# Second-layer attention: hand-off of the absorbed query PSUM bank from the scalar engine to the vector engine

A Trainium2 kernel in raw Bass, reviewed for correctness before it was run.

## The reference

~~~python
import numpy as np
import jax
import jax.numpy as jnp
def _softmax(x, axis=-1):
    return jax.nn.softmax(x, axis=axis)
def _gelu(x):
    return jax.nn.gelu(x, approximate=True)
def _silu(x):
    return jax.nn.silu(x)
def _sigmoid(x):
    return jax.nn.sigmoid(x)
def _layernorm(x, axis=-1, eps=1e-05):
    m = jnp.mean(x, axis=axis, keepdims=True)
    v = jnp.var(x, axis=axis, keepdims=True)
    return (x - m) / jnp.sqrt(v + eps)
def _scatter_add(tgt, idx, src, axis=0):
    return tgt.at[idx].add(src)
def _segment_sum(src, seg, n):
    return jax.ops.segment_sum(src, seg, n)
kernel_name = 'mk_flamingo_gated_d2_seqx_r8_7550d1'
def setup_inputs(seed: int=0):
    np.random.seed(seed)
    _w = jnp.asarray
    def _rec_inputs():
        import jax
        import jax.numpy as jnp
        _rk = jax.random.key(seed)
        x = 7.22e-05 + 1 * jax.random.normal(jax.random.fold_in(_rk, 1), (32, 100, 256), jnp.float32)
        _lenS = 100 - jax.random.randint(jax.random.fold_in(_rk, 7), (32,), 0, max(1, 100 // 4) + 1, jnp.int32)
        _lenS2 = 1444 - jax.random.randint(jax.random.fold_in(_rk, 8), (32,), 0, max(1, 1444 // 4) + 1, jnp.int32)
        _ctx_512P = jax.random.normal(jax.random.fold_in(_rk, 11), (32, 16, 64), jnp.float32)
        _ctx_512c = jax.random.dirichlet(jax.random.fold_in(_rk, 511), 0.3 * jnp.ones((16,), jnp.float32), (32, 1444))
        _ctx_512t = jnp.einsum('bsk,bkd->bsd', _ctx_512c, _ctx_512P)
        _ctx_512t = _ctx_512t * jax.lax.rsqrt(jnp.mean(jnp.square(_ctx_512t)) + 1e-12) * 0.953939
        ctx_512 = -0.000514642 + 1.00011 * (_ctx_512t + 0.3 * jax.random.normal(jax.random.fold_in(_rk, 611), (32, 1444, 64), jnp.float32))
        _g = jax.random.normal(jax.random.fold_in(_rk, 9001), (2, 2), jnp.float32)
        _g = jnp.sign(_g) * jnp.maximum(jnp.abs(_g), 1.0) + (_g == 0) * 1.0
        g_xattn = _g[0]
        g_ffn = _g[1]
        return (x, ctx_512, g_xattn, g_ffn)
    x, ctx_512, g_xattn, g_ffn = _rec_inputs()
    def _L0_xattn_setup():
        import jax, jax.numpy as jnp
        import numpy as np
        B, S, H, NH, L = (2, 256, 256, 16, 64)
        HD = H // NH
        key = jax.random.key(seed)
        k1, k2, k3, k4, k5 = jax.random.split(key, 5)
        scale = 0.02
        return {'q': jax.random.normal(k1, (B, S, H), dtype=jnp.float32), 'latent_kv': jax.random.normal(k2, (B, S, L), dtype=jnp.float32), 'Wq': jax.random.normal(k3, (H, H), dtype=jnp.float32) * scale, 'Wkv_expand': jax.random.normal(k4, (2 * H, L), dtype=jnp.float32) * scale, 'Wout': jax.random.normal(k5, (H, H), dtype=jnp.float32) * scale}
    _L0_xattn_all = _L0_xattn_setup()
    _L0_xattn_in = {k: v for k, v in _L0_xattn_all.items() if k in ('Wq', 'Wkv_expand', 'Wout')}
    del _L0_xattn_all
    def _L0_ffn_setup():
        import jax, jax.numpy as jnp
        import numpy as np
        HIDDEN = 256
        INTER = 176
        N_EXPERTS = 8
        TOP_K = 2
        BSZ, SEQ = (1, 256)
        key = jax.random.key(seed)
        k1, k2, k3, k4, k5 = jax.random.split(key, 5)
        scale_h = 1.0 / np.sqrt(HIDDEN)
        scale_i = 1.0 / np.sqrt(INTER)
        return {'hidden_states': jax.random.normal(k1, (BSZ, SEQ, HIDDEN), dtype=jnp.float32), 'router_w': jax.random.uniform(k2, (N_EXPERTS, HIDDEN), jnp.float32, -scale_h, scale_h), 'w_gate': jax.random.uniform(k3, (N_EXPERTS, INTER, HIDDEN), jnp.float32, -scale_h, scale_h), 'w_up': jax.random.uniform(k4, (N_EXPERTS, INTER, HIDDEN), jnp.float32, -scale_h, scale_h), 'w_down': jax.random.uniform(k5, (N_EXPERTS, HIDDEN, INTER), jnp.float32, -scale_i, scale_i)}
    _L0_ffn_all = _L0_ffn_setup()
    _L0_ffn_in = {k: v for k, v in _L0_ffn_all.items() if k in ('router_w', 'w_gate', 'w_up', 'w_down')}
    del _L0_ffn_all
    def _L1_xattn_setup():
        import jax, jax.numpy as jnp
        import numpy as np
        B, S, L = (2, 128, 128)
        DIM_Q, H, K, D_C, D_CQ, R = (256, 16, 128, 64, 192, 64)
        def _rope_tables(length, dim):
            inv = 1.0 / 10000.0 ** (jnp.arange(0, dim, 2, dtype=jnp.float32) / dim)
            f = jnp.arange(length, dtype=jnp.float32)[:, None] * inv[None, :]
            sin = jnp.repeat(jnp.sin(f), 2, axis=-1)
            cos = jnp.repeat(jnp.cos(f), 2, axis=-1)
            return (sin, cos)
        def _rotate_half(x):
            half = x.shape[-1] // 2
            return jnp.concatenate([-x[..., half:], x[..., :half]], axis=-1)
        def _apply_rope(x, sin, cos):
            return x * cos + _rotate_half(x) * sin
        key = jax.random.key(seed)
        ks = jax.random.split(key, 8)
        return {'hidden_q': jax.random.normal(ks[0], (B, S, DIM_Q), jnp.float32), 'kv_c': jax.random.normal(ks[1], (B, L, D_C), jnp.float32), 'Wq': jax.random.normal(ks[2], (H * K, DIM_Q), jnp.float32) / np.sqrt(DIM_Q).astype(np.float32), 'w_kc_q': jax.random.normal(ks[3], (H, K, D_CQ), jnp.float32) / np.sqrt(K).astype(np.float32), 'w_kc_kv': jax.random.normal(ks[4], (H, K, D_C), jnp.float32) / np.sqrt(K).astype(np.float32), 'W_qr': jax.random.normal(ks[5], (H, D_CQ, R), jnp.float32) / np.float32(np.sqrt(D_CQ) * np.sqrt(R)), 'W_kr': jax.random.normal(ks[6], (H, D_C, R), jnp.float32) / np.sqrt(D_C).astype(np.float32), 'Wo': jax.random.normal(ks[7], (DIM_Q, H * K), jnp.float32) / np.sqrt(H * K).astype(np.float32)}
    _L1_xattn_all = _L1_xattn_setup()
    _L1_xattn_in = {k: v for k, v in _L1_xattn_all.items() if k in ('Wq', 'w_kc_q', 'w_kc_kv', 'W_qr', 'W_kr', 'Wo')}
    del _L1_xattn_all
    def _L1_ffn_setup():
        import jax, jax.numpy as jnp
        import numpy as np
        B, S, D, F = (4, 256, 256, 1024)
        EPS = 1e-05
        def activation_quant(x):
            scale = 127.0 / jnp.clip(jnp.max(jnp.abs(x), axis=-1, keepdims=True), EPS, None)
            return jnp.clip(jnp.round(x * scale), -128.0, 127.0) / scale
        def weight_quant(w):
            scale = 1.0 / jnp.clip(jnp.mean(jnp.abs(w)), EPS, None)
            return jnp.clip(jnp.round(w * scale), -1.0, 1.0) / scale
        def bitlinear(x, w, b):
            xq = activation_quant(x)
            wq = weight_quant(w)
            return jnp.einsum('bsd,fd->bsf', xq, wq) + b
        def layernorm(x, gamma, beta):
            mu = jnp.mean(x, axis=-1, keepdims=True)
            var = jnp.var(x, axis=-1, keepdims=True)
            return (x - mu) * jax.lax.rsqrt(var + EPS) * gamma + beta
        key = jax.random.key(seed)
        ks = jax.random.split(key, 7)
        return {'x': jax.random.normal(ks[0], (B, S, D), dtype=jnp.float32), 'w1': jax.random.normal(ks[1], (F, D), dtype=jnp.float32) * D ** (-0.5), 'b1': jax.random.normal(ks[2], (F,), dtype=jnp.float32) * 0.01, 'gamma': jnp.ones((F,), dtype=jnp.float32), 'beta': jnp.zeros((F,), dtype=jnp.float32), 'w2': jax.random.normal(ks[3], (D, F), dtype=jnp.float32) * F ** (-0.5), 'b2': jax.random.normal(ks[4], (D,), dtype=jnp.float32) * 0.01}
    _L1_ffn_all = _L1_ffn_setup()
    _L1_ffn_in = {k: v for k, v in _L1_ffn_all.items() if k in ('w1', 'b1', 'gamma', 'beta', 'w2', 'b2')}
    del _L1_ffn_all
    return {'x': x, 'ctx_512': ctx_512, 'g_xattn': g_xattn, 'g_ffn': g_ffn, 'L0_xattn_Wq': _L0_xattn_in['Wq'], 'L0_xattn_Wkv_expand': _L0_xattn_in['Wkv_expand'], 'L0_xattn_Wout': _L0_xattn_in['Wout'], 'L0_ffn_router_w': _L0_ffn_in['router_w'], 'L0_ffn_w_gate': _L0_ffn_in['w_gate'], 'L0_ffn_w_up': _L0_ffn_in['w_up'], 'L0_ffn_w_down': _L0_ffn_in['w_down'], 'L1_xattn_Wq': _L1_xattn_in['Wq'], 'L1_xattn_w_kc_q': _L1_xattn_in['w_kc_q'], 'L1_xattn_w_kc_kv': _L1_xattn_in['w_kc_kv'], 'L1_xattn_W_qr': _L1_xattn_in['W_qr'], 'L1_xattn_W_kr': _L1_xattn_in['W_kr'], 'L1_xattn_Wo': _L1_xattn_in['Wo'], 'L1_ffn_w1': _L1_ffn_in['w1'], 'L1_ffn_b1': _L1_ffn_in['b1'], 'L1_ffn_gamma': _L1_ffn_in['gamma'], 'L1_ffn_beta': _L1_ffn_in['beta'], 'L1_ffn_w2': _L1_ffn_in['w2'], 'L1_ffn_b2': _L1_ffn_in['b2']}
def reference(x, ctx_512, g_xattn, g_ffn, L0_xattn_Wq, L0_xattn_Wkv_expand, L0_xattn_Wout, L0_ffn_router_w, L0_ffn_w_gate, L0_ffn_w_up, L0_ffn_w_down, L1_xattn_Wq, L1_xattn_w_kc_q, L1_xattn_w_kc_kv, L1_xattn_W_qr, L1_xattn_W_kr, L1_xattn_Wo, L1_ffn_w1, L1_ffn_b1, L1_ffn_gamma, L1_ffn_beta, L1_ffn_w2, L1_ffn_b2):
    import jax
    import jax.numpy as jnp
    def _L0_xattn_ref(q, latent_kv, Wq, Wkv_expand, Wout):
        import jax, jax.numpy as jnp
        import numpy as np
        B, S, H, NH, L = (2, 256, 256, 16, 64)
        HD = H // NH
        b, sq, _ = q.shape
        sk = latent_kv.shape[1]
        qp = q @ Wq.T
        kv = latent_kv @ Wkv_expand.T
        k, v = jnp.split(kv, 2, axis=-1)
        qh = qp.reshape(b, sq, NH, HD).transpose(0, 2, 1, 3)
        kh = k.reshape(b, sk, NH, HD).transpose(0, 2, 1, 3)
        vh = v.reshape(b, sk, NH, HD).transpose(0, 2, 1, 3)
        inv_sqrt_d = 1.0 / jnp.sqrt(jnp.float32(HD))
        scores = jnp.einsum('bhqd,bhkd->bhqk', qh, kh) * inv_sqrt_d
        causal = jnp.tril(jnp.ones((sq, sk), dtype=bool))
        scores = jnp.where(causal, scores, jnp.finfo(scores.dtype).min)
        attn = jax.nn.softmax(scores, axis=-1)
        out = jnp.einsum('bhqk,bhkd->bhqd', attn, vh)
        out = out.transpose(0, 2, 1, 3).reshape(b, sq, H)
        return out @ Wout.T
    def _L0_ffn_ref(hidden_states, router_w, w_gate, w_up, w_down):
        import jax, jax.numpy as jnp
        import numpy as np
        HIDDEN = 256
        INTER = 176
        N_EXPERTS = 8
        TOP_K = 2
        BSZ, SEQ = (1, 256)
        B, S, H = hidden_states.shape
        x = hidden_states.reshape(-1, H)
        T = x.shape[0]
        logits = jnp.einsum('th,eh->te', x.astype(jnp.float32), router_w.astype(jnp.float32))
        probs = jax.nn.softmax(logits, axis=-1)
        scores, topk_idx = jax.lax.top_k(probs, TOP_K)
        topk_w = scores / (jnp.sum(scores, axis=-1, keepdims=True) + 1e-20)
        g = jnp.einsum('th,eih->tei', x, w_gate)
        u = jnp.einsum('th,eih->tei', x, w_up)
        act = jax.nn.silu(g) * u
        y = jnp.einsum('tei,ehi->teh', act, w_down)
        comb = jnp.zeros((T, N_EXPERTS), x.dtype).at[jnp.arange(T)[:, None], topk_idx].set(topk_w.astype(x.dtype))
        out = jnp.einsum('te,teh->th', comb, y)
        return out.reshape(B, S, H)
    def _L1_xattn_ref(hidden_q, kv_c, Wq, w_kc_q, w_kc_kv, W_qr, W_kr, Wo):
        import jax, jax.numpy as jnp
        import numpy as np
        B, S, L = (2, 128, 128)
        DIM_Q, H, K, D_C, D_CQ, R = (256, 16, 128, 64, 192, 64)
        def _rope_tables(length, dim):
            inv = 1.0 / 10000.0 ** (jnp.arange(0, dim, 2, dtype=jnp.float32) / dim)
            f = jnp.arange(length, dtype=jnp.float32)[:, None] * inv[None, :]
            sin = jnp.repeat(jnp.sin(f), 2, axis=-1)
            cos = jnp.repeat(jnp.cos(f), 2, axis=-1)
            return (sin, cos)
        def _rotate_half(x):
            half = x.shape[-1] // 2
            return jnp.concatenate([-x[..., half:], x[..., :half]], axis=-1)
        def _apply_rope(x, sin, cos):
            return x * cos + _rotate_half(x) * sin
        Bv, Sv, _ = hidden_q.shape
        _, Lv, _ = kv_c.shape
        q_hk = (hidden_q @ Wq.T).reshape(Bv, Sv, H, K)
        q_big = jnp.einsum('bshk,hkq->bshq', q_hk, w_kc_q)
        sin_q, cos_q = _rope_tables(Sv, D_CQ)
        q_big = _apply_rope(q_big, sin_q[None, :, None, :], cos_q[None, :, None, :])
        sin_k, cos_k = _rope_tables(Lv, D_C)
        kv_r = _apply_rope(kv_c, sin_k[None], cos_k[None])
        q_r = jnp.einsum('bshq,hqr->bhsr', q_big, W_qr)
        k_r = jnp.einsum('bld,hdr->bhlr', kv_r, W_kr)
        scores = jnp.einsum('bhsr,bhlr->bhsl', q_r, k_r)
        attn = jax.nn.softmax(scores, axis=-1)
        ctx_c = jnp.einsum('bhsl,bld->bhsd', attn, kv_r)
        ctx_lat = jnp.einsum('bhsd,hkd->bhsk', ctx_c, w_kc_kv)
        ctx = ctx_lat.transpose(0, 2, 1, 3).reshape(Bv, Sv, H * K)
        return ctx @ Wo.T
    def _L1_ffn_ref(x, w1, b1, gamma, beta, w2, b2):
        import jax, jax.numpy as jnp
        import numpy as np
        B, S, D, F = (4, 256, 256, 1024)
        EPS = 1e-05
        def activation_quant(x):
            scale = 127.0 / jnp.clip(jnp.max(jnp.abs(x), axis=-1, keepdims=True), EPS, None)
            return jnp.clip(jnp.round(x * scale), -128.0, 127.0) / scale
        def weight_quant(w):
            scale = 1.0 / jnp.clip(jnp.mean(jnp.abs(w)), EPS, None)
            return jnp.clip(jnp.round(w * scale), -1.0, 1.0) / scale
        def bitlinear(x, w, b):
            xq = activation_quant(x)
            wq = weight_quant(w)
            return jnp.einsum('bsd,fd->bsf', xq, wq) + b
        def layernorm(x, gamma, beta):
            mu = jnp.mean(x, axis=-1, keepdims=True)
            var = jnp.var(x, axis=-1, keepdims=True)
            return (x - mu) * jax.lax.rsqrt(var + EPS) * gamma + beta
        h = bitlinear(x, w1, b1)
        h = jax.nn.gelu(h, approximate=False)
        h = layernorm(h, gamma, beta)
        return bitlinear(h, w2, b2)
    x = x + jnp.tanh(g_xattn[0]) * _L0_xattn_ref(_layernorm(x, axis=-1), ctx_512, L0_xattn_Wq, L0_xattn_Wkv_expand, L0_xattn_Wout)
    x = x + jnp.tanh(g_ffn[0]) * _L0_ffn_ref(_layernorm(x, axis=-1), L0_ffn_router_w, L0_ffn_w_gate, L0_ffn_w_up, L0_ffn_w_down)
    x = x + jnp.tanh(g_xattn[1]) * _L1_xattn_ref(_layernorm(x, axis=-1), ctx_512, L1_xattn_Wq, L1_xattn_w_kc_q, L1_xattn_w_kc_kv, L1_xattn_W_qr, L1_xattn_W_kr, L1_xattn_Wo)
    x = x + jnp.tanh(g_ffn[1]) * _L1_ffn_ref(_layernorm(x, axis=-1), L1_ffn_w1, L1_ffn_b1, L1_ffn_gamma, L1_ffn_beta, L1_ffn_w2, L1_ffn_b2)
    return x
_drawn_inputs = setup_inputs
def setup_inputs(seed=0):
    import zlib
    import numpy as np
    out = dict(_drawn_inputs(seed))
    spreads = {'g_ffn': (-1.0, 0.2), 'L1_ffn_gamma': (1.0, 0.2), 'L1_ffn_beta': (0.0, 0.1)}
    factors = {'L0_xattn_Wq': 50.435, 'L1_ffn_b1': 4.82, 'L1_ffn_b2': 8.0}
    for name, (base, spread) in spreads.items():
        noise = np.random.default_rng([zlib.crc32(name.encode()), seed]).standard_normal(out[name].shape)
        drawn = base * np.exp(spread * noise) if base else spread * noise
        out[name] = jnp.asarray(drawn.astype(out[name].dtype))
    for name, factor in factors.items():
        out[name] = (out[name] * factor).astype(out[name].dtype)
    return out
~~~

## The kernel before

This version failed with a data race:

~~~text
PsumBankConflict: PSUM bank conflict (core 0): DVE READ(c_o_ps) and the earlier Activation READ(c_o_ps) both use PSUM bank 4, partitions 0-31, and nothing orders them: the earlier instruction is Activation instruction #500 and engine DVE is only synchronized with Activation instructions through #499. Two engines may not access one 2048-byte PSUM bank within the same 32-partition quadrant at the same time, reads included and whether or not their bytes overlap (here partitions 0-63 on Activation and 0-63 on DVE): the bank is one single-ported RAM per partition and the hardware does not arbitrate. On trn2 the NEFF runs to completion and NRT reports TRAINIUM_NC_ERROR_TYPE_PSUM_COLLISION (NRT_EXEC_COMPLETED_WITH_ERR, code 1004), a colliding read can return corrupted data and a colliding Activation or DVE write is mostly dropped; measured for every pairing of a PE write, an Activation read or write and a DVE read or write in one block, clean across quadrants and across banks. Order the two with a semaphore wait, or put them on different banks. (neuron-cc's scheduler fences such pairs, in a pass concourse does not run; Tile serializes the accesses to each PSUM bank.)
Prior Instruction I-6100 : ACT Activation out=[dt.float32r@c_q1_set+409600:[[6400, 64], [1600, 4], [1, 100]]] in=[dt.float32@c_o_ps_set+512:[[1024, 64], [1, 400]], 0, 1, 0] func=ActivationFunctionType.Copy  update:S[c_q1_ready]++1
[cut]
~~~

Parts that the change does not touch are left out, as marked.

~~~python
from contextlib import ExitStack
import concourse.bass as bass
from concourse import mybir
F32 = mybir.dt.float32
F32R = mybir.dt.float32r
BF16 = mybir.dt.bfloat16
U32 = mybir.dt.uint32
ALU = mybir.AluOpType
ACT = mybir.ActivationFunctionType
AX = mybir.AxisListType
B, S, D = 32, 100, 256
LK, DL = 1444, 64
G = 4
NG = B // G
T = G * S
KT = D // 128
H = 16
HD = D // H
E, I = 8, 176
RAW = E * I * KT
IT = E * I // 128
HK, CQ, R = 128, 192, 64
HALF = CQ // 2
NT = 12
KP = 121
CH = 2
CQS = H * S // CH
QT = [128] * 6 + [32]
F = 1024
EPS = 1e-5
PRIMED = 1
ROUND = 12582912.0
# ... lines 33 to 61 left out
def phase_l0_attention(nc, outer, sem, io, m):
    NQ = 4
    counters = []
    with ExitStack() as ctx:
        sb = lambda n, s, d=F32: ctx.enter_context(nc.sbuf_tensor(n, s, d))
        ps = lambda n, s, d=F32: ctx.enter_context(nc.psum_tensor(n, s, d))
# ... lines 68 to 108 left out
        NLOAD = 7
        NW = 11
        BESIDE_MM, BESIDE_OUT = ((0, 1, 2), (3,), (4,), (5, 6)), ((0, 1, 2), (3,), (), (4, 5, 6))
        ND = 9
# ... lines 113 to 391 left out
def phase_moe(nc, outer, sem, io, m):
    counters = []
    with ExitStack() as ctx:
        sb = lambda n, s, d=F32: ctx.enter_context(nc.sbuf_tensor(n, s, d))
        ps = lambda n, s, d=F32: ctx.enter_context(nc.psum_tensor(n, s, d))
# ... lines 397 to 399 left out
        RING = 4
# ... lines 401 to 433 left out
        NW = 4
        NR = 11 + 4 * G
        LN_AT = 4
# ... lines 437 to 674 left out
def phase_l1_weights(nc, outer, sem, io, m):
    with ExitStack() as ctx:
        sb = lambda n, s, d=F32: ctx.enter_context(nc.sbuf_tensor(n, s, d))
        ps = lambda n, s, d=F32: ctx.enter_context(nc.psum_tensor(n, s, d))
# ... lines 679 to 735 left out
def phase_l1_attention(nc, outer, sem, io, m):
    NQT = len(QT)
    NU = G * CH * NT
    LAG = 2
    CT = CH * NT
    HEADS = [2 * i for i in range(H // 2)] + [2 * i + 1 for i in range(H // 2)]
    VW = DL + 2
    with ExitStack() as ctx:
        counters = []
        sb = lambda n, s, d=F32: ctx.enter_context(nc.sbuf_tensor(n, s, d))
        ps = lambda n, s, d=F32: ctx.enter_context(nc.psum_tensor(n, s, d))
# ... lines 747 to 775 left out
        wide_ready, roped, rot_ready = count("c_wide_ready"), count("c_roped"), count("c_rot_ready")
        q_ps_ready, q1_ready, q2_ready = count("c_q_ps_ready"), count("c_q1_ready"), count("c_q2_ready")
        kv_loaded, kv_roped, kva_ready = sem("c_kv_loaded"), count("c_kv_roped"), count("c_kva_ready")
        vh_ready, v_ready = count("c_vh_ready"), count("c_v_ready")
        kt_ready, k1_hi, k1_ready, k2_ready = count("c_kt_ready"), count("c_k1_hi"), count("c_k1_ready"), count("c_k2_ready")
        maxs_ready, mneg_ready, row_ready, row_copied = count("c_maxs_ready"), count("c_mneg_ready"), count("c_row_ready"), count("c_row_copied")
        s_ready, exp_ready, ph_ready, pl_ready = count("c_s_ready"), count("c_exp_ready"), count("c_ph_ready"), count("c_pl_ready")
        pv_done, on_ready, rden_ready, ct_ready = count("c_pv_done"), count("c_on_ready"), count("c_rden_ready"), count("c_ct_ready")
        den_loaded, rdb_row, rdb_loaded = sem("c_den_loaded"), sem("c_rdb_row"), sem("c_rdb_loaded")
        f_ready, x_added = count("c_f_ready"), count("c_x_added")
        parts = ((0, 0), (0, 1), (1, 0))
        def beside_head(i):
            todo = []
            if i == 3:
                todo.append(("keys", 0))
            if i == 6:
                todo.append(("project", -1))
            if 9 <= i < 9 + NQT:
                todo.append(("max", 0, 0, i - 9))
            return todo
        LATER, NEXT = (0, 1, 2, 4, 5, 6, 7), (13, 14, 16, 17, 18, 20, 21)
        def beside_tile(j, c, r):
            at, todo = c * NT + r, []
            if at in LATER:
                todo.append(("max", j, 1, LATER.index(at)))
            if at == 8 and j > 0:
                todo.append(("project", j - 1))
            if at == 9:
                todo.append(("row", j, 1))
            if j + 1 < G:
                if at == 11:
                    todo.append(("keys", j + 1))
                if at in NEXT:
                    todo.append(("max", j + 1, 0, NEXT.index(at)))
                if at == 22:
                    todo.append(("row", j + 1, 0))
            elif at == 17:
                todo.append(("rows",))
            return todo
        def tiles():
            for u in range(NU):
                yield u, u // CT, u // NT % CH, u % NT
        with nc.Block() as block:
            @block.sync
            def _(sp):
                for c in counters:
                    sp.sem_inc(c, PRIMED)
                def load_rows(g):
                    sp.dma_start(xa[:], io["spill"][:, bass.ds(g * G * D, G * D)].rearrange("s (b d) -> s b d", b=G)).then_inc(xa_loaded, 16)
                def load_residual(b, j):
                    sp.dma_start(xr[:, j, :], io["spill"][:, bass.ds(b * D, D)]).then_inc(xr_loaded, 16)
                def load_keys(b):
                    src = io["ctx_512"][bass.ds(b, 1)].rearrange("b l d -> (b l) d")
                    main = src[0:NT * 120].rearrange("(p r) d -> p r d", r=NT)
                    sp.dma_start(kv[0:120], main).then_inc(kv_loaded, 16)
                    sp.dma_start(kv[120:121, 0:4, :], src[1440:1444].unsqueeze(0)).then_inc(kv_loaded, 16)
                    sp.dma_start(kv[120:121, 4:NT, :], src[1432:1440].unsqueeze(0)).then_inc(kv_loaded, 16)
                def spread_denominators(ch):
                    sp.wait_ge(on_ready, PRIMED + (ch + 1) * 2)
                    sp.dma_start(den[:], onum[DL:DL + 1, :].rearrange("o (p f) -> o p f", p=S)).then_inc(den_loaded, 16)
                    sp.wait_ge(rden_ready, PRIMED + ch + 1)
                    sp.dma_start(io["den"].rearrange("(p f) -> p f", p=S), rden[:]).then_inc(rdb_row, 16)
                    sp.wait_ge(rdb_row, 16 * (ch + 1))
                    sp.wait_ge(ct_ready, PRIMED + ch)
                    sp.dma_start(rdb[:], io["den"].partition_broadcast(DL)).then_inc(rdb_loaded, 16)
                def group(it, more):
                    for j in range(G):
                        b = it * G + j
                        spread_denominators(b * CH)
                        if j == 0 and more:
                            sp.wait_ge(xt_ps_ready, PRIMED + (it + 1) * KT)
                            sp.sem_inc(m.carrier, 1)
                            load_rows(it + 1)
                        spread_denominators(b * CH + 1)
                        if more or j + 2 < G:
                            sp.wait_ge(kva_ready, PRIMED + (b + 2) * 2)
                            sp.sem_inc(m.carrier, 1)
                            load_keys(b + 2)
                        sp.wait_ge(x_added, PRIMED + b + 1)
                        sp.sem_inc(m.carrier, 1)
                        sp.dma_start(io["spill"][:, bass.ds(b * D, D)], xr[:, j, :]).then_inc(x_stored, 16)
                        if more:
                            sp.wait_ge(x_stored, 16 * (b + 1))
                            sp.sem_inc(m.carrier, 1)
                            load_residual(b + G, j)
                load_rows(0)
                sp.dma_start(qcos[:], io["qcos"]).then_inc(t_loaded, 16)
                sp.dma_start(qsin[:], io["qsin"]).then_inc(t_loaded, 16)
                sp.dma_start(kcos[:], io["kcos"]).then_inc(t_loaded, 16)
                sp.dma_start(ksin[:], io["ksin"]).then_inc(t_loaded, 16)
                load_keys(0)
                for j in range(G):
                    load_residual(j, j)
                sp.wait_ge(kva_ready, PRIMED + 2)
                sp.sem_inc(m.carrier, 1)
                load_keys(1)
                with sp.Fori(0, NG - 1) as it:
                    group(it, True)
                group(NG - 1, False)
                sp.wait_ge(kv_loaded, B * 48)
                sp.wait_ge(t_loaded, 16 * 4)
                sp.wait_ge(xa_loaded, 16 * NG)
                sp.wait_ge(xr_loaded, 16 * B)
                sp.sem_inc(m.carrier, 1)
                sp.wait_ge(x_stored, 16 * B)
                sp.sem_inc(m.carrier, 1)
            @block.gpsimd
            def _(g):
                def deviation(n):
                    g.wait_ge(ln, PRIMED + (n + 1) * (2 * G + 1))
                    g.tensor_tensor(rstd[:], ve[:], m.mhalf[0:S, 0:G], ALU.pow).then_inc(rstd_ready, 1)
                def rotate_keys(b):
                    if not isinstance(b, int):
                        g.wait_ge(kt_ready, PRIMED + b * 3)
                    g.wait_ge(kv_loaded, (b + 1) * 48)
                    g.wait_ge(v_ready, PRIMED + b)
                    g.tensor_tensor(kva[:], kv[:], kcos[:], ALU.mult).then_inc(kv_roped, 1)
                    g.wait_ge(kv_roped, PRIMED + 2 * b + 1)
                    g.tensor_tensor(kv[:], kv[:], ksin[:], ALU.mult).then_inc(kv_roped, 1)
                    g.wait_ge(kv_roped, PRIMED + 2 * b + 2)
                    for a in range(2):
                        c0 = slice(a * DL // 2, (a + 1) * DL // 2)
                        c1 = slice((1 - a) * DL // 2, (2 - a) * DL // 2)
                        g.tensor_tensor(kva[:, :, c0], kva[:, :, c0], kv[:, :, c1], ALU.add).then_inc(kva_ready, 1)
                    g.wait_ge(kva_ready, PRIMED + 2 * b + 2)
                def split_values(b, i):
                    hi, lo = val[:, i, :, 0, 0:DL], val[:, i, :, 1, 0:DL]
                    g.sem_inc(m.carrier, 1)
                    g.tensor_copy(hi, kva[:]).then_inc(vh_ready, 1)
                    g.wait_ge(vh_ready, PRIMED + b + 1)
                    g.tensor_tensor(lo, kva[:], hi.bitcast(F32), ALU.subtract).then_inc(v_ready, 1)
                def copy_keys(b, j):
                    g.wait_ge(k1_hi, PRIMED + (b + 1) * 3)
                    g.sem_inc(m.carrier, 1)
                    g.tensor_copy(k2[j % 2][0:DL, :], k1[j % 2][0:DL, :]).then_inc(k2_ready, 1)
                def head(gi):
                    for i in range(H):
                        n = gi * H + i
                        if i >= 2:
                            g.wait_ge(q_ps_ready, PRIMED + n - 1)
                        for a in range(2):
                            g.wait_ge(roped, PRIMED + 4 * n + 2 * (a + 1))
                            g.tensor_tensor(rot[:, i % 2, a, :], rc[:, a, :], rs[:, a, :], ALU.add).then_inc(rot_ready, 1)
                        if i == 5:
                            copy_keys(gi * G, 0)
                def group(it, more):
                    for j in range(G):
                        b = it * G + j
                        if more or j + 1 < G:
                            rotate_keys(b + 1)
                            g.wait_ge(pv_done, PRIMED + b * CT)
                            split_values(b + 1, (j + 1) % 2)
                        if j + 1 < G:
                            copy_keys(b + 1, j + 1)
                        elif more:
                            deviation(it + 1)
                deviation(0)
                g.wait_ge(t_loaded, 16 * 4)
                rotate_keys(0)
                split_values(0, 0)
                head(0)
                with g.Fori(0, NG - 1) as it:
                    group(it, True)
                    head(it + 1)
                group(NG - 1, False)
            @block.vector
            def _(v):
                def row_stats(n):
                    v.wait_ge(xa_loaded, 16 * (n + 1))
                    layernorm_stats(v, lambda j: xa[:, j, :], stats, mv, ve, G, ln, n * (2 * G + 1), m.carrier)
                def normalise_rows(n):
                    v.wait_ge(rstd_ready, PRIMED + n + 1)
                    for j in range(G):
                        v.tensor_scalar(xa[:, j, :], xa[:, j, :], mv[:, j, 0:1], rstd[:, j:j + 1],
                                        ALU.subtract, ALU.mult).then_inc(xn_ready, 1)
                def split_rows(n):
                    for k in range(KT):
                        v.wait_ge(xt_ps_ready, PRIMED + n * KT + k + 1)
                        v.tensor_copy(xt[0][:, k, :], m_ps[:, k, 0:T]).then_inc(split_hi, 1)
                        v.wait_ge(split_hi, PRIMED + n * KT + k + 1)
                        v.tensor_tensor(xt[1][:, k, :], m_ps[:, k, 0:T], xt[0][:, k, :].bitcast(F32), ALU.subtract).then_inc(xt_ready, 1)
                def split_keys(b, j):
                    for k in range(3):
                        cols = slice(k * 4 * KP, (k + 1) * 4 * KP)
                        v.wait_ge(k1_hi, PRIMED + b * 3 + k + 1)
                        v.tensor_tensor(k1[j % 2][DL:128, cols], m_ps[0:DL, k, 0:4 * KP], k1[j % 2][0:DL, cols].bitcast(F32),
                                        ALU.subtract).then_inc(k1_ready, 1)
                def reduce_max(ch, t):
                    n = QT[t]
                    v.wait_ge(maxs_ready, PRIMED + ch * NQT + t + 1)
                    v.tensor_reduce(mneg[0:n, t, DL:DL + 1], m_ps[0:n, :, 0:4 * KP], AX.XY, ALU.max, negate=True).then_inc(mneg_ready, 1)
                def invert(ch):
                    v.wait_ge(den_loaded, 16 * (ch + 1))
                    v.reciprocal(rden[:], den[:]).then_inc(rden_ready, 1)
                def normalise(ch, c):
                    v.wait_ge(rdb_loaded, 16 * (ch + 1))
                    v.tensor_tensor(ct[c * DL:(c + 1) * DL, :], onum[0:DL, :], rdb[:], ALU.mult).then_inc(ct_ready, 1)
                def add_x(b, j):
                    v.wait_ge(f_ready, PRIMED + b + 1)
                    v.wait_ge(xr_loaded, 16 * (b + 1))
                    v.scalar_tensor_tensor(xr[:, j, :], m_ps[0:S, 2, 0:D], m.tg[0:S, 1:2], xr[:, j, :], ALU.mult, ALU.add).then_inc(x_added, 1)
                def head(gi, prev):
                    def low_queries(i):
                        n, h = gi * H + i, HEADS[i]
                        cols = slice((h % 2) * CQS + (h // 2) * S, (h % 2) * CQS + (h // 2 + 1) * S)
                        v.wait_ge(q1_ready, PRIMED + 2 * n + 1)
                        v.tensor_tensor(q2[0:DL, :, cols], o_ps[0:DL, 1, 0:T].rearrange("p (b s) -> p b s", b=G),
                                        q1[0:DL, :, cols].bitcast(F32), ALU.subtract).then_inc(q2_ready, 1)
                    for i in range(H):
                        n = gi * H + i
                        v.wait_ge(wide_ready, PRIMED + n + 1)
                        for a in range(2):
                            if i >= 1:
                                v.wait_ge(rot_ready, PRIMED + 2 * n - 1 + a)
                            for dst, tab, half in ((rc, qcos, a), (rs, qsin, 1 - a)):
                                v.tensor_tensor(dst[:, a, :].rearrange("p (b s) -> p b s", b=G),
                                                wide_bank(i, half)[0:HALF, 0:T].rearrange("p (b s) -> p b s", b=G),
                                                tab[:, half, :].unsqueeze(1).broadcast_to((HALF, G, S)), ALU.mult).then_inc(roped, 1)
                        if i >= 2:
                            low_queries(i - 2)
                        if prev and i == 1:
                            invert(gi * G * CH - 1)
                        if prev and i == 4:
                            normalise(gi * G * CH - 1, 1)
                        for what, *at in beside_head(i):
                            if what == "keys":
                                split_keys(gi * G, 0)
                            if what == "project" and prev:
                                add_x(gi * G - 1, G - 1)
                            if what == "max":
                                reduce_max(gi * G * CH, at[2])
                    low_queries(H - 2)
                    low_queries(H - 1)
                def group(it, more):
                    for u, j, c, r in tiles():
                        n = it * NU + u
                        ch = (it * G + j) * CH + c
                        v.wait_ge(ph_ready, PRIMED + n + 1)
                        if u >= 2:
                            v.wait_ge(pv_done, PRIMED + n - 1)
                        else:
                            v.wait_ge(pv_done, PRIMED + it * NU)
                        v.tensor_tensor(pl[0:keys_of(r), u % 2, :], p[0:keys_of(r), u % 2, :], ph[0:keys_of(r), u % 2, :].bitcast(F32),
                                        ALU.subtract).then_inc(pl_ready, 1)
                        if (j, c) != (0, 0) and r == 3:
                            invert(ch - 1)
                        if (j, c) != (0, 0) and r == 6:
                            normalise(ch - 1, 1 - c)
                        for what, *at in beside_tile(j, c, r):
                            if what == "keys":
                                split_keys(it * G + at[0], at[0])
                            if what == "max":
                                reduce_max((it * G + at[0]) * CH + at[1], at[2])
                            if what == "project":
                                add_x(it * G + at[0], at[0])
                            if what == "rows" and more:
                                split_rows(it + 1)
                        if more and (j, c, r) == (G - 1, 0, 8):
                            row_stats(it + 1)
                        if more and (j, c, r) == (G - 1, 1, 0):
                            normalise_rows(it + 1)
                for i in range(2):
                    v.memset(k2[i][DL:DL + 1, :].bitcast(F32), 1.0).then_inc(consts, 1)
                v.memset(mneg[:].bitcast(F32), 0.0).then_inc(consts, 1)
                v.memset(val[:, :, :, 0, DL:VW].bitcast(F32), 1.0).then_inc(consts, 1)
                v.memset(val[:, :, :, 1, DL:VW].bitcast(F32), 0.0).then_inc(consts, 1)
                row_stats(0)
                normalise_rows(0)
                v.wait_ge(consts, PRIMED + 5)
                v.wait_ge(t_loaded, 16 * 4)
                v.wait_ge(xr_loaded, 16 * G)
                split_rows(0)
                head(0, False)
                with v.Fori(0, NG - 1) as it:
                    group(it, True)
                    head(it + 1, True)
                group(NG - 1, False)
                invert(B * CH - 1)
                normalise(B * CH - 1, 1)
                add_x(B - 1, G - 1)
                v.wait_ge(x_added, PRIMED + B)
            @block.scalar
            def _(a):
                def copy_queries(gi, i):
                    n, h = gi * H + i, HEADS[i]
                    cols = slice((h % 2) * CQS + (h // 2) * S, (h % 2) * CQS + (h // 2 + 1) * S)
                    a.wait_ge(q_ps_ready, PRIMED + n + 1)
                    for half in range(2):
                        a.activation(q1[half * DL:(half + 1) * DL, :, cols], o_ps[0:DL, 1, 0:T].rearrange("p (b s) -> p b s", b=G),
                                     ACT.Copy).then_inc(q1_ready, 1)
                def copy_keys(b, j):
                    for k in range(3):
                        a.wait_ge(kt_ready, PRIMED + b * 3 + k + 1)
                        a.activation(k1[j % 2][0:DL, k * 4 * KP:(k + 1) * 4 * KP], m_ps[0:DL, k, 0:4 * KP], ACT.Copy).then_inc(k1_hi, 1)
                def copy_row(ch, j, c):
                    a.wait_ge(row_ready, PRIMED + ch + 1)
                    a.activation(q2[DL:DL + 1, j, c * CQS:(c + 1) * CQS], m_flat[DL:DL + 1, 0:CQS], ACT.Copy).then_inc(row_copied, 1)
                def drain(ch):
                    a.wait_ge(pv_done, PRIMED + (ch + 1) * NT)
                    a.wait_ge(ct_ready, PRIMED + ch)
                    for i in range(2):
                        a.activation(onum[:, i * CQS // 2:(i + 1) * CQS // 2], o_ps[0:DL + 1, i, 0:CQS // 2], ACT.Copy).then_inc(on_ready, 1)
                def head(gi):
                    for i in range(H):
                        if i >= 2:
                            copy_queries(gi, i - 2)
                        for what, *at in beside_head(i):
                            if what == "keys":
                                copy_keys(gi * G, 0)
                    copy_queries(gi, H - 2)
                    copy_queries(gi, H - 1)
                    copy_row(gi * G * CH, 0, 0)
                def group(it):
                    for u, j, c, r in tiles():
                        n = it * NU + u
                        ch, k = (it * G + j) * CH + c, keys_of(r)
                        for i in range(2):
                            a.wait_ge(s_ready, PRIMED + 2 * n + i + 1)
                            if u >= 2:
                                a.wait_ge(pl_ready, PRIMED + n - 1)
                            else:
                                a.wait_ge(pl_ready, PRIMED + it * NU)
                            a.activation(p[0:k, u % 2, i * CQS // 2:(i + 1) * CQS // 2], s_ps[0:k, (2 * u + i) % 3, 0:CQS // 2], ACT.Exp).then_inc(exp_ready, 1)
                        if (j, c) != (0, 0) and r == LAG - 1:
                            drain(ch - 1)
                        a.wait_ge(exp_ready, PRIMED + 2 * n + 2)
                        if u >= 2:
                            a.wait_ge(pv_done, PRIMED + n - 1)
                        a.activation(ph[0:k, u % 2, :], p[0:k, u % 2, :], ACT.Copy).then_inc(ph_ready, 1)
                        for what, *at in beside_tile(j, c, r):
                            if what == "keys":
                                copy_keys(it * G + at[0], at[0])
                            if what == "row":
                                copy_row((it * G + at[0]) * CH + at[1], *at)
                    drain((it * G + G) * CH - 1)
                head(0)
                with a.Fori(0, NG - 1) as it:
                    group(it)
                    head(it + 1)
                group(NG - 1)
            @block.tensor
            def _(pe):
                def turn_rows(n):
                    pe.wait_ge(xn_ready, PRIMED + (n + 1) * G)
                    for k in range(KT):
                        for j in range(G):
                            mm = pe.transpose(m_ps[:, k, j * S:(j + 1) * S], xa[:, j, k * 128:(k + 1) * 128], m.ident[0:S, 0:S])
                        mm.then_inc(xt_ps_ready, 1)
                def turn_keys(b, j):
                    pe.wait_ge(kva_ready, PRIMED + (b + 1) * 2)
                    pe.sem_inc(m.carrier, 1)
                    for k in range(3):
                        for r in range(4 * k, 4 * k + 4):
                            mm = pe.transpose(m_ps[0:DL, k, (r - 4 * k) * KP:(r - 4 * k + 1) * KP], kva[:, r, :], m.ident[0:KP, 0:KP])
                        mm.then_inc(kt_ready, 1)
                def maxima(b, j, c, t):
                    ch, n = b * CH + c, QT[t]
                    if t > 0:
                        pe.wait_ge(mneg_ready, PRIMED + ch * NQT + t)
                    elif c == 0:
                        pe.wait_ge(k1_ready, PRIMED + (b + 1) * 3)
                    else:
                        pe.wait_ge(row_copied, PRIMED + ch)
                    for k in range(3):
                        mm = pe.matmul(m_ps[0:n, k, 0:4 * KP], q1[:, j, c * CQS + t * 128:c * CQS + t * 128 + n],
                                       k1[j % 2][:, k * 4 * KP:(k + 1) * 4 * KP], start=True, stop=True)
                    mm.then_inc(maxs_ready, 1)
                def maxima_row(b, c):
                    ch = b * CH + c
                    pe.wait_ge(mneg_ready, PRIMED + (ch + 1) * NQT)
                    for t, n in enumerate(QT):
                        mm = pe.matmul(m_ps[0:DL + 1, t // 4, (t % 4) * 128:(t % 4) * 128 + n], mneg[0:n, t, :],
                                       m.identr[0:n, 0:n], start=True, stop=True)
                    mm.then_inc(row_ready, 1)
                def project(b):
                    pe.wait_ge(ct_ready, PRIMED + (b + 1) * CH)
                    for hh in range(H // 2):
                        mm = pe.matmul(m_ps[0:S, 2, 0:D], ct[:, hh * S:(hh + 1) * S], m.cvo[:, hh, :], start=(hh == 0), stop=(hh == H // 2 - 1))
                    mm.then_inc(f_ready, 1)
                def head(gi, prev):
                    def wide(i):
                        if i >= 2:
                            pe.wait_ge(roped, PRIMED + 4 * (gi * H + i - 1))
                        elif i == 1 and prev:
                            pe.wait_ge(on_ready, PRIMED + gi * G * CH * 2)
                        for a in range(2):
                            for q, (w, x) in enumerate(parts):
                                for k in range(KT):
                                    mm = pe.matmul(wide_bank(i, a)[0:HALF, 0:T], m.a[w][:, k, HEADS[i], a * HALF:(a + 1) * HALF], xt[x][:, k, :],
                                                   start=(q == 0 and k == 0), stop=(q == 2 and k == KT - 1))
                        mm.then_inc(wide_ready, 1)
                    def absorbed(i):
                        n = gi * H + i
                        pe.wait_ge(rot_ready, PRIMED + 2 * (n + 1))
                        if i >= 1:
                            pe.wait_ge(q1_ready, PRIMED + 2 * n)
                            pe.wait_ge(q2_ready, PRIMED + n)
                        for a in range(2):
                            mm = pe.matmul(o_ps[0:DL, 1, 0:T], m.mqk[:, a, HEADS[i], :], rot[:, i % 2, a, :], start=(a == 0), stop=(a == 1))
                        mm.then_inc(q_ps_ready, 1)
                    pe.wait_ge(xt_ready, PRIMED + (gi + 1) * KT)
                    for i in range(H):
                        wide(i)
                        if i >= 2:
                            absorbed(i - 2)
                        for what, *at in beside_head(i):
# ... lines 1182 to 1188 left out
                            if what == "max":
                                if at[2] == 0:
                                    pe.wait_ge(q1_ready, PRIMED + 2 * (gi * H + H // 2))
                                    if prev:
                                        pe.wait_ge(x_added, PRIMED + gi * G)
# ... lines 1194 to 1196 left out
                    maxima_row(gi * G, 0)
                    pe.wait_ge(q1_ready, PRIMED + 2 * (gi + 1) * H)
                    pe.wait_ge(q2_ready, PRIMED + (gi + 1) * H)
                def group(it, more):
# ... lines 1201 to 1264 left out
def phase_l1_ffn(nc, outer, sem, io, m):
    FT = F // 128
    GD = 8
    ND = B // GD
    with ExitStack() as ctx:
        counters = []
        sb = lambda n, s, d=F32: ctx.enter_context(nc.sbuf_tensor(n, s, d))
        ps = lambda n, s, d=F32: ctx.enter_context(nc.psum_tensor(n, s, d))
# ... lines 1273 to 1309 left out
        NPRE = 16
        NX = GD + 5 + 1 + 2 + 1
        NXQ = NX - 1
        NS = 6
# ... lines 1314 to 1576 left out
def build(nc, io):
    with ExitStack() as outer:
        sb = lambda n, s, d=F32: outer.enter_context(nc.sbuf_tensor(n, s, d))
        sem = lambda n: outer.enter_context(nc.semaphore(n))
# ... lines 1581 to 1585 left out
        io["spill"] = nc.dram_tensor("x_spill", (S, B * D), F32, kind="Internal").ap()
        io["den"] = nc.dram_tensor("l1_denominators", (CQS,), F32, kind="Internal").ap()
        with ExitStack() as l1:
            sl = lambda n, s, d=F32: l1.enter_context(nc.sbuf_tensor(n, s, d))
# ... lines 1590 to 1592 left out
            with nc.sbuf_tensor("x_rows", [S, B * D], F32) as m.x, nc.sbuf_tensor("raw_weights", [128, 3 * RAW], F32) as early:
# ... lines 1594 to 1635 left out
def kernel(**inputs):
# ... lines 1637 to 1659 left out
    for n, v in lay.items():
        arrays[f"in_{n}"] = v
        io[n] = nc.dram_tensor(f"in_{n}", v.shape, F32, kind="ExternalInput").ap()
    io["out"] = nc.dram_tensor("out_rows", (B, S, D), F32, kind="ExternalOutput").ap()
# ... lines 1664 to 1667 left out
~~~

## The change

The head stage of the second attention layer turns each absorbed query in PSUM into a rounded high part `q1`, written twice by the scalar engine, and a low part `q2`, computed by the vector engine as the difference. Both engines read the same PSUM bank. The change makes the vector engine start its subtraction only after both scalar copies of that head have completed, so the two engines take turns on the bank. Counts and waits elsewhere stay as they were.

~~~diff
--- before.py
+++ after.py
@@ -977,9 +977,9 @@
                 def head(gi, prev):
                     def low_queries(i):
                         n, h = gi * H + i, HEADS[i]
                         cols = slice((h % 2) * CQS + (h // 2) * S, (h % 2) * CQS + (h // 2 + 1) * S)
-                        v.wait_ge(q1_ready, PRIMED + 2 * n + 1)
+                        v.wait_ge(q1_ready, PRIMED + 2 * n + 2)
                         v.tensor_tensor(q2[0:DL, :, cols], o_ps[0:DL, 1, 0:T].rearrange("p (b s) -> p b s", b=G),
                                         q1[0:DL, :, cols].bitcast(F32), ALU.subtract).then_inc(q2_ready, 1)
                     for i in range(H):
                         n = gi * H + i
~~~

## The check

The check is the build for the chip, then a run in the instruction-level simulator with its race detector on. The run must end, and the outputs must be finite and agree with the reference within bounds. The ways it can end:

A. it passes
B. a data race: two accesses to the same memory (SBUF, PSUM or DRAM) that nothing orders, a PSUM bank conflict among them
C. a semaphore race: a wait that different increments can meet, or an increment or clear that is not ordered with a wait and can change what the wait sees
D. deadlock or hang: instructions wait on each other for ever, whether the build finds the cycle, the simulator stops, or the run times out
E. NaN or inf turns up in an output or on the way
F. wrong values: finite, but they differ from the reference by more than the check allows
G. a read of memory that was never written or still holds another tile's data, or an access out of bounds
H. the build refuses the kernel: no space, an operand or instruction that the hardware rules do not allow, or a check of the builder such as low-precision accumulation
I. the chip stops the program with an error

## The review, before the run

**The reported conflict.** The named ACT instruction writes `c_q1_set+409600`. With a 6400-element row that is partition 64, column 0, so it is the `half = 1` copy of the very first head. `copy_queries` increments `q1_ready` once per half, so item n's increments bring it to `PRIMED + 2n + 1` and `PRIMED + 2n + 2`. The old wait covered only the first. The new wait, `PRIMED + 2 * n + 2`, covers both reads of `o_ps[0:DL, 1, 0:T]`. Only ACT adds to `q1_ready` after the priming, and ACT works in item order, so no other increment can satisfy the wait early.

**Same bank, next item.** `absorbed(i)` waits for `q1_ready >= PRIMED + 2 * n` and `q2_ready >= PRIMED + n`, so PE writes only after both readers of the previous item. ACT reads item n+1 only after `q_ps_ready`, so it cannot meet DVE's read of item n. Item 0 of a later head has no such wait. The previous head ends with `pe.wait_ge(q2_ready, PRIMED + (gi + 1) * H)`, and `wide(1)` waits for the last `drain` through `on_ready`. Safe.

**Deadlock.** ACT's copies wait only for `q_ps_ready`. PE's `absorbed(i-2)` needs the rotated operand of i-2 and the previous item's `q1` and `q2`, none of which depends on the `q2` now held back. DVE multiplies item i before `low_queries(i - 2)`, and `wide(i)` needs only `roped` for items up to i-2. No cycle appears. The final count is 2·128 + 1, equal to the last wait at n = 127.

**Other ACT/DVE meetings in PSUM.**
- `m_ps`, keys: `split_keys` waits for `k1_hi` at `b * 3 + k + 1`, so DVE reads bank k after ACT has left it. Safe.
- `m_ps`, row: `copy_row` reads partition 64, banks 0 and 1. The next full-height read by DVE follows PE matmuls or transposes that wait for `row_copied` or `k1_ready`. The latter follows ACT's later `copy_keys` in ACT order. Safe.
- `m_ps` bank 2, `add_x`: the head waits for `x_added` before the maxima. The matching waits in PE's `group` are not shown. They would guard a plain write-after-read.
- `s_ps` and `o_ps` bank 0 as wide banks: `wide_bank` is not shown. The waits fit four rotating banks made of `s_ps` and `o_ps[:, 0]`. ACT's last exponentials precede PE's last value product through `ph_ready` and `pl_ready`. DVE's head reads precede the group through `q2_ready`. Safe on that reading.

**SBUF reuse.**
- `q1` and `q2`: the next head's writes follow PE's score reads through `q_ps_ready` and `q1_ready`.
- `p`, `ph`, `pl`: two slots, guarded by `pl_ready` and `pv_done` at n - 1, which is tile u-2 complete.
- `onum`, `den`, `rden`, `rdb`: `on_ready`, `den_loaded`, `rden_ready`, `rdb_row`, `rdb_loaded` and `ct_ready` form a closed chain. `drain(ch)` waits for `ct_ready >= PRIMED + ch`, which is `normalise(ch - 1)` done.
- `ct`: DVE waits for `f_ready` in `add_x` before the following `normalise` overwrites it.

**Shapes and numerics.** No operand, shape or dtype changes. `q2` is computed from the same PSUM data and the same `q1[0:DL]`, so the wait cannot alter values. The risk in values is inherited: quantiser rounding in the last feed-forward and top-2 routing. The attention keeps high and low parts of queries, keys and values, which suggests a sufficient margin.

**Least trust.** The old version stopped at the first head of this phase, so that report says nothing about the rest of it or about `phase_l1_ffn`, most of which is hidden. The Trainium skill's page "PSUM — Partial Sum Buffer" counts read against read on one bank and quadrant as a collision, so a similar pair could still sit in the last phase. Nothing in the visible code shows one.

Chances: A 0.70, B 0.14, C 0.02, D 0.03, E 0.01, F 0.07, G 0.01, H 0.01, I 0.01.

Forecast: A

## The result

The version failed with a semaphore race.

~~~text
SemaphoreRace: DVE (I-4750) waits for semaphore $169 c_xr_loaded >= 80, which can be met by SP (I-3412) (incremented it to 80) and also by SP (I-3625) (incremented it to 128): on hardware the wait may pass after either.
~~~

## The repair

A later version passed the same check. Against the failing version:

~~~diff
--- before.py
+++ after.py
@@ -764,19 +764,19 @@
         ph, pl = sb("c_ph", [KP, 2, CQS], F32R), sb("c_pl", [KP, 2, CQS], F32R)
         onum, rdb, ct = sb("c_onum", [65, CQS]), sb("c_rdb", [DL, CQS]), sb("c_ct", [128, CQS])
         den, rden = sb("c_den", [S, CQS // S]), sb("c_rden", [S, CQS // S])
         s_ps = ps("c_s_ps", [128, 3, 512])
         o_ps = ps("c_o_ps", [128, 2, 512])
         m_ps = ps("c_m_ps", [128, 3, 512])
         m_flat = m_ps[:, :, :].rearrange("p a n -> p (a n)")
         wide_bank = lambda i, a: (s_ps[:, 2 * (i % 2) + a, :] if (i % 2, a) != (1, 1) else o_ps[:, 0, :])
         t_loaded, consts = sem("c_t_loaded"), count("c_consts")
-        xa_loaded, xr_loaded, x_stored = sem("c_xa_loaded"), sem("c_xr_loaded"), sem("c_x_stored")
+        xa_loaded, xr_loaded, x_stored = sem("c_xa_loaded"), [sem(f"c_xr_loaded{j}") for j in range(G)], sem("c_x_stored")
         ln, rstd_ready, xn_ready = count("c_ln"), count("c_rstd_ready"), count("c_xn_ready")
         xt_ps_ready, split_hi, xt_ready = count("c_xt_ps_ready"), count("c_split_hi"), count("c_xt_ready")
         wide_ready, roped, rot_ready = count("c_wide_ready"), count("c_roped"), count("c_rot_ready")
         q_ps_ready, q1_ready, q2_ready = count("c_q_ps_ready"), count("c_q1_ready"), count("c_q2_ready")
         kv_loaded, kv_roped, kva_ready = sem("c_kv_loaded"), count("c_kv_roped"), count("c_kva_ready")
         vh_ready, v_ready = count("c_vh_ready"), count("c_v_ready")
         kt_ready, k1_hi, k1_ready, k2_ready = count("c_kt_ready"), count("c_k1_hi"), count("c_k1_ready"), count("c_k2_ready")
         maxs_ready, mneg_ready, row_ready, row_copied = count("c_maxs_ready"), count("c_mneg_ready"), count("c_row_ready"), count("c_row_copied")
         s_ready, exp_ready, ph_ready, pl_ready = count("c_s_ready"), count("c_exp_ready"), count("c_ph_ready"), count("c_pl_ready")
@@ -817,19 +817,19 @@
                 yield u, u // CT, u // NT % CH, u % NT
         with nc.Block() as block:
             @block.sync
             def _(sp):
                 for c in counters:
                     sp.sem_inc(c, PRIMED)
                 def load_rows(g):
                     sp.dma_start(xa[:], io["spill"][:, bass.ds(g * G * D, G * D)].rearrange("s (b d) -> s b d", b=G)).then_inc(xa_loaded, 16)
                 def load_residual(b, j):
-                    sp.dma_start(xr[:, j, :], io["spill"][:, bass.ds(b * D, D)]).then_inc(xr_loaded, 16)
+                    sp.dma_start(xr[:, j, :], io["spill"][:, bass.ds(b * D, D)]).then_inc(xr_loaded[j], 16)
                 def load_keys(b):
                     src = io["ctx_512"][bass.ds(b, 1)].rearrange("b l d -> (b l) d")
                     main = src[0:NT * 120].rearrange("(p r) d -> p r d", r=NT)
                     sp.dma_start(kv[0:120], main).then_inc(kv_loaded, 16)
                     sp.dma_start(kv[120:121, 0:4, :], src[1440:1444].unsqueeze(0)).then_inc(kv_loaded, 16)
                     sp.dma_start(kv[120:121, 4:NT, :], src[1432:1440].unsqueeze(0)).then_inc(kv_loaded, 16)
                 def spread_denominators(ch):
                     sp.wait_ge(on_ready, PRIMED + (ch + 1) * 2)
                     sp.dma_start(den[:], onum[DL:DL + 1, :].rearrange("o (p f) -> o p f", p=S)).then_inc(den_loaded, 16)
@@ -869,19 +869,20 @@
                 sp.wait_ge(kva_ready, PRIMED + 2)
                 sp.sem_inc(m.carrier, 1)
                 load_keys(1)
                 with sp.Fori(0, NG - 1) as it:
                     group(it, True)
                 group(NG - 1, False)
                 sp.wait_ge(kv_loaded, B * 48)
                 sp.wait_ge(t_loaded, 16 * 4)
                 sp.wait_ge(xa_loaded, 16 * NG)
-                sp.wait_ge(xr_loaded, 16 * B)
+                for j in range(G):
+                    sp.wait_ge(xr_loaded[j], 16 * NG)
                 sp.sem_inc(m.carrier, 1)
                 sp.wait_ge(x_stored, 16 * B)
                 sp.sem_inc(m.carrier, 1)
             @block.gpsimd
             def _(g):
                 def deviation(n):
                     g.wait_ge(ln, PRIMED + (n + 1) * (2 * G + 1))
                     g.tensor_tensor(rstd[:], ve[:], m.mhalf[0:S, 0:G], ALU.pow).then_inc(rstd_ready, 1)
                 def rotate_keys(b):
@@ -964,21 +965,21 @@
                     n = QT[t]
                     v.wait_ge(maxs_ready, PRIMED + ch * NQT + t + 1)
                     v.tensor_reduce(mneg[0:n, t, DL:DL + 1], m_ps[0:n, :, 0:4 * KP], AX.XY, ALU.max, negate=True).then_inc(mneg_ready, 1)
                 def invert(ch):
                     v.wait_ge(den_loaded, 16 * (ch + 1))
                     v.reciprocal(rden[:], den[:]).then_inc(rden_ready, 1)
                 def normalise(ch, c):
                     v.wait_ge(rdb_loaded, 16 * (ch + 1))
                     v.tensor_tensor(ct[c * DL:(c + 1) * DL, :], onum[0:DL, :], rdb[:], ALU.mult).then_inc(ct_ready, 1)
-                def add_x(b, j):
+                def add_x(b, j, n):
                     v.wait_ge(f_ready, PRIMED + b + 1)
-                    v.wait_ge(xr_loaded, 16 * (b + 1))
+                    v.wait_ge(xr_loaded[j], 16 * (n + 1))
                     v.scalar_tensor_tensor(xr[:, j, :], m_ps[0:S, 2, 0:D], m.tg[0:S, 1:2], xr[:, j, :], ALU.mult, ALU.add).then_inc(x_added, 1)
                 def head(gi, prev):
                     def low_queries(i):
                         n, h = gi * H + i, HEADS[i]
                         cols = slice((h % 2) * CQS + (h // 2) * S, (h % 2) * CQS + (h // 2 + 1) * S)
                         v.wait_ge(q1_ready, PRIMED + 2 * n + 2)
                         v.tensor_tensor(q2[0:DL, :, cols], o_ps[0:DL, 1, 0:T].rearrange("p (b s) -> p b s", b=G),
                                         q1[0:DL, :, cols].bitcast(F32), ALU.subtract).then_inc(q2_ready, 1)
                     for i in range(H):
@@ -995,19 +996,19 @@
                             low_queries(i - 2)
                         if prev and i == 1:
                             invert(gi * G * CH - 1)
                         if prev and i == 4:
                             normalise(gi * G * CH - 1, 1)
                         for what, *at in beside_head(i):
                             if what == "keys":
                                 split_keys(gi * G, 0)
                             if what == "project" and prev:
-                                add_x(gi * G - 1, G - 1)
+                                add_x(gi * G - 1, G - 1, gi - 1)
                             if what == "max":
                                 reduce_max(gi * G * CH, at[2])
                     low_queries(H - 2)
                     low_queries(H - 1)
                 def group(it, more):
                     for u, j, c, r in tiles():
                         n = it * NU + u
                         ch = (it * G + j) * CH + c
                         v.wait_ge(ph_ready, PRIMED + n + 1)
@@ -1021,44 +1022,43 @@
                             invert(ch - 1)
                         if (j, c) != (0, 0) and r == 6:
                             normalise(ch - 1, 1 - c)
                         for what, *at in beside_tile(j, c, r):
                             if what == "keys":
                                 split_keys(it * G + at[0], at[0])
                             if what == "max":
                                 reduce_max((it * G + at[0]) * CH + at[1], at[2])
                             if what == "project":
-                                add_x(it * G + at[0], at[0])
+                                add_x(it * G + at[0], at[0], it)
                             if what == "rows" and more:
                                 split_rows(it + 1)
                         if more and (j, c, r) == (G - 1, 0, 8):
                             row_stats(it + 1)
                         if more and (j, c, r) == (G - 1, 1, 0):
                             normalise_rows(it + 1)
                 for i in range(2):
                     v.memset(k2[i][DL:DL + 1, :].bitcast(F32), 1.0).then_inc(consts, 1)
                 v.memset(mneg[:].bitcast(F32), 0.0).then_inc(consts, 1)
                 v.memset(val[:, :, :, 0, DL:VW].bitcast(F32), 1.0).then_inc(consts, 1)
                 v.memset(val[:, :, :, 1, DL:VW].bitcast(F32), 0.0).then_inc(consts, 1)
                 row_stats(0)
                 normalise_rows(0)
                 v.wait_ge(consts, PRIMED + 5)
                 v.wait_ge(t_loaded, 16 * 4)
-                v.wait_ge(xr_loaded, 16 * G)
                 split_rows(0)
                 head(0, False)
                 with v.Fori(0, NG - 1) as it:
                     group(it, True)
                     head(it + 1, True)
                 group(NG - 1, False)
                 invert(B * CH - 1)
                 normalise(B * CH - 1, 1)
-                add_x(B - 1, G - 1)
+                add_x(B - 1, G - 1, NG - 1)
                 v.wait_ge(x_added, PRIMED + B)
             @block.scalar
             def _(a):
                 def copy_queries(gi, i):
                     n, h = gi * H + i, HEADS[i]
                     cols = slice((h % 2) * CQS + (h // 2) * S, (h % 2) * CQS + (h // 2 + 1) * S)
                     a.wait_ge(q_ps_ready, PRIMED + n + 1)
                     for half in range(2):
                         a.activation(q1[half * DL:(half + 1) * DL, :, cols], o_ps[0:DL, 1, 0:T].rearrange("p (b s) -> p b s", b=G),
~~~

## Why

**The fault.** All residual loads share one semaphore:

`sp.dma_start(xr[:, j, :], io["spill"][:, bass.ds(b * D, D)]).then_inc(xr_loaded, 16)`

`add_x` tells batches apart only by count: `v.wait_ge(xr_loaded, 16 * (b + 1))`. That count identifies load b if load b's increment is known to have landed before load b+1 can add anything, and no line waits on `xr_loaded` for more than 64 between loads 4 to 7.

**The counts.** Before the loop SP issues four loads, which bring the semaphore to 64. DVE waits for all four with `v.wait_ge(xr_loaded, 16 * G)`. The waits of `add_x` for b = 0 to 3 (16, 32, 48, 64) therefore hold already.

In trip `it = 0`, SP does the following for each j. It waits for `x_added` at `PRIMED + b + 1`, stores the row, waits for `x_stored`, and calls `load_residual(b + G, j)`. The four loads, for batches 4 to 7, take the total to 80, 96, 112 and 128. Before the drain at the very end, SP never waits on `xr_loaded`, and DVE's waits for b = 1 to 3 hold already at 64, so no wait on it for more than 64 stands between loads 4, 5, 6 and 7.

On DVE, `add_x` for b = 0, 1, 2 comes in `group(0)`, at tile 8 of j = 1, 2, 3. For b = 3 it comes in the following `head`, at `i == 6`. DVE's next wait on `xr_loaded` is for b = 4, in trip `it = 1`, j = 1, tile 8: 16 · 5 = 80. By then `x_added` stands at `PRIMED + 4`, so all four loads may have been issued. To the detector the wait asks for any 16 of 64 increments, although only load 4 fills the slot that is about to be read.

That matches the message. The increment to 80 is the fifth load (b = 4, j = 0), and the one to 128 is the eighth (b = 7, j = 3). Why the tool names the eighth rather than the sixth or seventh is not settled.

**Not a product of the change.** The diff touches only the `q1_ready` wait. These lines were already in the earlier version, whose run stopped in the first `head`, before this wait. The `q1_ready` wait stayed at `PRIMED + 2 * n + 2` in the version that passed.

**The repair.** `xr_loaded` becomes one semaphore per slot j, `load_residual` increments `xr_loaded[j]`, and `add_x` waits for `16 * (n + 1)`, n being the group index. On one such semaphore the next load is issued only after `x_added` of the same slot's previous batch. That `add_x` has itself waited for the previous load's full 16. At most one load per semaphore is in flight, so only that load's increments can meet the wait. This cures the fault rather than hiding it.

The new argument (`it`, `gi - 1`, `NG - 1`) carries the count. SP's final loop waits for 16 · 8 = 128 on each slot, which replaces `16 * B` on the shared semaphore. The deleted `v.wait_ge(xr_loaded, 16 * G)` is no part of the cure: each first `add_x` now waits for 16 on its own slot.

Any use of `xr_loaded` in a left-out line would have had to change with the list, and the diff shows none. So no hidden wait on `xr_loaded` ordered these loads.

## On a chip

By the Trainium skill's page "DMA: Bandwidth & Descriptors", a transfer's engines finish independently, and a wait on a semaphore shared by two DMAs in flight can pass before the earlier one has landed. Here SP waits for `x_stored` of a later store on its own queue before it issues the next load, and the code separates load 4 from its wait by roughly a whole group of work, so harm is unlikely; no chip run is shown.

## The review in hindsight

The review tested the changed wait properly: "Only ACT adds to `q1_ready` after the priming, and ACT works in item order, so no other increment can satisfy the wait early." It never put that question to `xr_loaded`. The list under "SBUF reuse" runs through `q1`, `p`, `onum`, `den`, `rdb` and `ct` and leaves out `xr`. `add_x` appears only for its PSUM bank and for freeing `ct`. C got 0.02.

The check needed only visible lines: `load_residual(b + G, j)` inside SP's j loop, with no wait on `xr_loaded` between loads, against `v.wait_ge(xr_loaded, 16 * (b + 1))`. Counting from 64 gives up to four loads issued, with no wait on `xr_loaded` for more than 64 between them, when DVE waits for 80.

It rightly noted that the old report "says nothing about the rest" of the phase, but as a danger still left that paragraph named only another PSUM pair, in the last phase. Its reading of the `q1_ready` fix holds: that line is unchanged in the version that passed.

## What to carry to other kernels

When a run stopped early, the code after that point is unchecked, so a correct fix for the reported fault says little about the rest. For every semaphore that several DMAs increment, count how many may be in flight when a wait looks at it. A threshold short of the total of all that may have been issued by then does not by itself identify a particular transfer. For a ring of G prefetched slots, one semaphore per slot, as in the repair, keeps the slots' loads apart; check also that the next load into a slot is ordered after a wait for the previous one and after the last use of the slot's old data.
